# Two-layer graph network: mean aggregation, attention with running maximum, residual normalization

A Trainium2 kernel in Tile, and a series of changes to it. Each change is traced through the code, then its result is given.

The kernel projects the nodes in seven groups of seven blocks (`n0`), then walks 196 groups of four edge columns (`e0`), gathering source rows, adding the edge product from TensorE and scattering sums into four DRAM tables with an accumulating DMA. After normalization (`n1`) a second edge pass (`e1`) gathers `xl_t` rows and running rows from `run_t`, updates a running maximum and weighted sums, and scatters the rows back. An equality matrix `eq` merges edges of one column that share a destination, and `put_i` sends all but the first of them to spare rows. `n2` combines the tables, applies the layer-wide normalization and the residual, and writes `out`. Tile derives every semaphore from the accesses to tiles, DRAM tables included, and a slot is reused only after all accessors of its earlier tile are done.

## The inputs

The reference program's inputs, by name, type and shape:

~~~text
x: float32 [6250, 128]
src: int32 [100000]
dst: int32 [100000]
edge_attr_64: float32 [100000, 64]
L0_gnn_W_edge: float32 [64, 128]
L0_gnn_W_ne: float32 [256, 128]
L0_gnn_b_ne: float32 [128]
L0_gnn_W_self: float32 [128, 128]
L0_gnn_b_self: float32 [128]
L1_gnn_w_l: float32 [128, 128]
L1_gnn_b_l: float32 [128]
L1_gnn_w_r: float32 [128, 128]
L1_gnn_b_r: float32 [128]
L1_gnn_att: float32 [4, 32]
L1_gnn_bias: float32 [128]
L1_gnn_ln_w: float32 [128]
L1_gnn_ln_b: float32 [128]
~~~

## The kernel

This version passes the check below.

~~~python
from contextlib import ExitStack
import concourse.bass as bass
import concourse.tile as tile
from concourse import mybir
from concourse.masks import make_identity
from concourse._compat import with_exitstack
F32 = mybir.dt.float32
I32 = mybir.dt.int32
AF = mybir.ActivationFunctionType
OP = mybir.AluOpType
AX = mybir.AxisListType
P = 128
N = 6250
E = 100000
D = 128
DE = 64
H, C = 4, 32
SLOPE = 0.2
EPS = 1e-5
NB = -(-N // P)
NP = NB * P
TAIL = N - (NB - 1) * P
BG = 7
NG = NB // BG
G = 4
CH = 16
T = 784
LAST = E - (P - 1) * T
K0 = G
K1 = 3 * G
RA, RB = 2, 4
W0 = D + 1
HW = C + 1
WX = D
WM = WX + H
W1 = WM + H * HW
NR = NP + P
BIG = 1e30
@with_exitstack
def gnn_resnorm(
    ctx: ExitStack,
    tc: tile.TileContext,
    x, src, dst, ea, w_edge, w_ne, b_ne, w_self, b_self,
    w_l, b_l, w_r, b_r, att, bias, ln_w, ln_b, out,
):
    nc = tc.nc
    PSUM = bass.MemoryType.PSUM
    const = ctx.enter_context(tc.tile_pool(name="const", bufs=1))
    dram = ctx.enter_context(tc.tile_pool(name="dram", bufs=1, space=bass.MemoryType.DRAM))
    xw_t = dram.tile([NP, D], F32, name="xw_t")
    xl_t = dram.tile([NP, D], F32, name="xl_t")
    sum_t = [dram.tile([NR, W0], F32, name=f"sum_t{k}") for k in range(K0)]
    run_t = [dram.tile([NR, W1], F32, name=f"run_t{k}") for k in range(K1)]
    def blocks(t, c0, c1, g):
        return t[g * BG * P:(g + 1) * BG * P, c0:c1].rearrange("(b p) d -> p b d", p=P)
    ident = const.tile([P, P], F32, name="ident")
    make_identity(nc, ident)
    ones = const.tile([P, P], F32, name="ones")
    nc.vector.memset(ones, 1.0)
    before = const.tile([P, P], F32, name="before")
    nc.gpsimd.affine_select(out=before, in_=ones, pattern=[[-1, P]], compare_op=OP.is_gt, fill=0.0,
                            base=0, channel_multiplier=1)
    valid = const.tile([P, 1], F32, name="valid")
    nc.gpsimd.affine_select(out=valid, in_=ones[:, 0:1], pattern=[[0, 1]], compare_op=OP.is_gt, fill=0.0,
                            base=TAIL, channel_multiplier=-1)
    spare = const.tile([P, 1], F32, name="spare")
    nc.gpsimd.iota(spare, pattern=[[0, 1]], base=NP, channel_multiplier=1,
                   allow_small_or_imprecise_dtypes=True)
    def row(ap, n):
        t = const.tile([P, n], F32, name=f"row_{ap.tensor.name}")
        nc.sync.dma_start(t, bass.AP(tensor=ap.tensor, offset=ap.offset, ap=[[0, P], [1, n]]))
        return t
    def edges_of(name, ap, fill):
        t = const.tile([P, T], I32, name=name)
        nc.vector.memset(t, fill)
        for p0, p1 in ((0, 112), (112, P - 1)):
            nc.sync.dma_start(t[p0:p1], ap[p0 * T:p1 * T].rearrange("(p t) -> p t", t=T))
        nc.sync.dma_start(t[P - 1:P, 0:LAST], ap[(P - 1) * T:E].rearrange("(p t) -> p t", p=1))
        return t
    src_i = edges_of("src_i", src, 0)
    dst_i = edges_of("dst_i", dst, N)
    dst_f = const.tile([P, T], F32, name="dst_f")
    nc.vector.tensor_copy(dst_f, dst_i)
    dst_s = const.tile([P, T], F32, name="dst_s")
    nc.vector.tensor_scalar(dst_s, dst_f, spare, None, op0=OP.subtract)
    put_i = const.tile([P, T], I32, name="put_i")
    wc = const.tile([P, 2 * D], F32, name="wc")
    w_xs = const.tile([P, 2 * D], F32, name="w_xs")
    b_xs = const.tile([P, 2 * D], F32, name="b_xs")
    w_lr = const.tile([P, 2 * D], F32, name="w_lr")
    b_lr = const.tile([P, 2 * D], F32, name="b_lr")
    nc.sync.dma_start(w_xs[:, 0:D], w_ne[0:D, :])
    nc.sync.dma_start(w_xs[:, D:], w_self)
    nc.scalar.dma_start(w_lr[:, 0:D], w_l)
    nc.scalar.dma_start(w_lr[:, D:], w_r)
    for t, k, v in ((b_xs, 0, b_ne), (b_xs, 1, b_self), (b_lr, 0, b_l), (b_lr, 1, b_r)):
        nc.scalar.dma_start(t[:, k * D:(k + 1) * D], bass.AP(tensor=v.tensor, offset=v.offset, ap=[[0, P], [1, D]]))
    att_b, bias_b, lnw_b, lnb_b = (row(v, D) for v in (att, bias, ln_w, ln_b))
    lself = const.tile([P, NB, H], F32, name="lself")
    x1 = const.tile([P, NB, D], F32, name="x1")
    def over(t, n):
        return t.unsqueeze(1).to_broadcast([P, n, t.shape[1]])
    def normed(pool, y, z):
        st = pool.tile([P, BG, nc.vector.BN_STATS_DIM], F32, name="ln_st")
        mv = pool.tile([P, BG, nc.vector.BN_AGGR_DIM], F32, name="ln_mv")
        for b in range(BG):
            nc.vector.bn_stats(st[:, b, :], y[:, b, :])
            nc.vector.bn_aggr(mv[:, b, :], st[:, b, :])
        rs = pool.tile([P, BG], F32, name="ln_rs")
        nc.vector.tensor_scalar(rs, mv[:, :, 1], EPS, None, op0=OP.add)
        nc.scalar.activation(rs, rs, AF.Sqrt)
        nc.vector.reciprocal(rs, rs)
        for b in range(BG):
            nc.vector.tensor_scalar(z[:, b, :], y[:, b, :], mv[:, b, 0:1], rs[:, b:b + 1],
                                    op0=OP.subtract, op1=OP.mult)
    with tc.tile_pool(name="n0", bufs=2) as pool, tc.tile_pool(name="n0p", bufs=2, space=PSUM) as ps:
        zero = pool.tile([P, NR // P * W0], F32, name="zero", bufs=1)
        nc.gpsimd.memset(zero, 0.0)
        for t in sum_t:
            nc.scalar.dma_start(t.rearrange("(p r) d -> p (r d)", p=P), zero)
        we2 = pool.tile([P, D], F32, name="we2", bufs=1)
        wn2 = pool.tile([P, D], F32, name="wn2", bufs=1)
        nc.sync.dma_start(we2[0:DE], w_edge)
        nc.sync.dma_start(we2[DE:], w_edge)
        nc.sync.dma_start(wn2, w_ne[D:, :])
        pt = ps.tile([P, 2, D], F32, name="pt")
        nc.tensor.transpose(pt[:, 0, :], we2, ident)
        weT = pool.tile([P, D], F32, name="weT", bufs=1)
        nc.vector.tensor_copy(weT, pt[:, 0, :])
        pw = ps.tile([P, 2 * D], F32, name="pw")
        nc.tensor.matmul(pw[:, 0:D], weT, wn2, start=True, stop=True)
        nc.vector.memset(wc, 0.0)
        nc.vector.tensor_copy(wc[0:DE, 0:D], pw[0:DE, 0:D])
        nc.vector.tensor_copy(wc[DE:, D:], pw[DE:, 0:D])
        for g in range(NG):
            xb = pool.tile([P, BG, D], F32, name="xb")
            b0 = g * BG
            if g < NG - 1:
                nc.sync.dma_start(xb, x[b0 * P:(b0 + BG) * P, :].rearrange("(b p) d -> p b d", p=P))
            else:
                nc.vector.memset(xb[:, BG - 1, :], 0.0)
                nc.sync.dma_start(xb[:, 0:BG - 1, :],
                                  x[b0 * P:(NB - 1) * P, :].rearrange("(b p) d -> p b d", p=P))
                nc.sync.dma_start(xb[0:TAIL, BG - 1, :], x[(NB - 1) * P:, :])
            xw = pool.tile([P, BG, D], F32, name="xw")
            for b in range(BG):
                pt = ps.tile([P, 2, D], F32, name="pt")
                nc.tensor.transpose(pt[:, 0, :], xb[:, b, :], ident)
                xT = pool.tile([P, D], F32, name="xT")
                nc.scalar.copy(xT, pt[:, 0, :])
                pw = ps.tile([P, 2 * D], F32, name="pw")
                nc.tensor.matmul(pw, xT, w_xs, start=True, stop=True)
                nc.vector.tensor_add(xw[:, b, :], pw[:, 0:D], b_xs[:, 0:D])
                nc.vector.tensor_add(x1[:, b0 + b, :], pw[:, D:], b_xs[:, D:])
            nc.vector.tensor_add(x1[:, b0:b0 + BG, :], x1[:, b0:b0 + BG, :], xb)
            nc.sync.dma_start(blocks(xw_t, 0, D, g), xw)
    def same(ps, pool, g):
        pd = ps.tile([P, G, P], F32, name="pd", bufs=2)
        for j in range(G):
            t = g * G + j
            nc.tensor.transpose(pd[:, j, :], dst_f[:, t:t + 1].to_broadcast([P, P]), ident)
        eq = pool.tile([P, G, P], F32, name="eq")
        nc.vector.tensor_tensor(eq, pd, dst_f[:, g * G:(g + 1) * G].unsqueeze(2).to_broadcast([P, G, P]),
                                op=OP.is_equal)
        return eq
    def gather(to, table, index, t):
        nc.gpsimd.indirect_dma_start(
            out=to, out_offset=None, in_=table[0:NP, :],
            in_offset=bass.IndirectOffsetOnAxis(ap=index[:, t:t + 1], axis=0))
    with tc.tile_pool(name="e0", bufs=3) as pool, tc.tile_pool(name="e0p", bufs=2, space=PSUM) as ps:
        msgs = []
        for i in range(3):
            m = pool.tile([P, G, W0], F32, name=f"msg{i}", bufs=1)
            nc.vector.memset(m[:, :, D:], 1.0)
            msgs.append(m)
        EF, XG = {}, {}
        def load_edges(c):
            f = EF[c] = pool.tile([P, CH, DE], F32, name="ef")
            t0 = c * CH
            v = ea[0:(P - 1) * T, :].rearrange("(p t) d -> p t d", t=T)
            for p0, p1 in ((0, 112), (112, P - 1)):
                nc.sync.dma_start(f[p0:p1], v[p0:p1, t0:t0 + CH, :])
            e0 = (P - 1) * T + t0 if t0 < LAST else t0
            nc.sync.dma_start(f[P - 1:P], ea[e0:e0 + CH, :].rearrange("(p t) d -> p t d", p=1))
        def gather0(g):
            XG[g] = pool.tile([P, G, D], F32, name="xg", bufs=4)
            for j in range(G):
                gather(XG[g][:, j, :], xw_t, src_i, g * G + j)
        assert LAST % CH == 0 and CH % G == 0 and T % CH == 0
        ahead = 2
        for c in range(2):
            load_edges(c)
        for g in range(ahead):
            gather0(g)
        for g in range(T // G):
            c, o = divmod(g * G, CH)
            if o == 0 and c + 2 < T // CH:
                load_edges(c + 2)
            if g + ahead < T // G:
                gather0(g + ahead)
            eq = same(ps, pool, g)
            cnt = pool.tile([P, G], F32, name="cnt")
            tmp = pool.tile([P, G, P], F32, name="tmp")
            nc.vector.tensor_tensor(tmp, eq, over(before, G), op=OP.mult)
            nc.vector.tensor_reduce(cnt, tmp, AX.X, OP.add)
            first = pool.tile([P, G], F32, name="first")
            nc.vector.scalar_tensor_tensor(first, cnt, 0.0, dst_s[:, g * G:(g + 1) * G],
                                           op0=OP.is_equal, op1=OP.mult)
            nc.vector.tensor_scalar(put_i[:, g * G:(g + 1) * G], first, spare, None, op0=OP.add)
            pt = ps.tile([P, G // 2, P], F32, name="pt")
            for a in range(G // 2):
                nc.tensor.transpose(pt[:, a, :], EF[c][:, o + 2 * a:o + 2 * a + 2, :], ident)
            fT = pool.tile([P, G // 2, P], F32, name="fT")
            nc.scalar.copy(fT, pt)
            ph = ps.tile([P, G, D], F32, name="ph")
            for a in range(G // 2):
                nc.tensor.matmul(ph[:, 2 * a:2 * a + 2, :], fT[:, a, :], wc, start=True, stop=True)
            xg = XG.pop(g)
            nc.vector.tensor_add(xg, ph, xg)
            msg = msgs[g % 3]
            nc.scalar.activation(msg[:, :, 0:D], xg, AF.Relu)
            rows = pool.tile([P, G, W0], F32, name="rows")
            for a in range(G // 2):
                pa = ps.tile([P, 2, W0], F32, name="pa")
                for b in range(2):
                    nc.tensor.matmul(pa[:, b, :], eq[:, 2 * a + b, :], msg[:, 2 * a + b, :], start=True, stop=True)
                nc.scalar.copy(rows[:, 2 * a:2 * a + 2, :], pa)
            for j in range(G):
                t = g * G + j
                nc.gpsimd.indirect_dma_start(
                    out=sum_t[j][:, :], out_offset=bass.IndirectOffsetOnAxis(ap=put_i[:, t:t + 1], axis=0),
                    in_=rows[:, j, :], in_offset=None, compute_op=OP.add)
    late = ctx.enter_context(tc.tile_pool(name="late", bufs=1))
    xl = late.tile([P, NB, D], F32, name="xl")
    with tc.tile_pool(name="n1", bufs=2) as pool, tc.tile_pool(name="n1p", bufs=2, space=PSUM) as ps:
        for g in range(NG):
            b0 = g * BG
            s = pool.tile([P, K0, BG, W0], F32, name="s")
            for k in range(K0):
                (nc.sync, nc.scalar)[k % 2].dma_start(s[:, k], blocks(sum_t[k], 0, W0, g))
            nc.vector.tensor_add(s[:, 0:2], s[:, 0:2], s[:, 2:4])
            nc.vector.tensor_add(s[:, 0], s[:, 0], s[:, 1])
            rc = pool.tile([P, BG], F32, name="rc")
            nc.vector.tensor_scalar(rc, s[:, 0, :, D], 1.0, None, op0=OP.max)
            nc.vector.reciprocal(rc, rc)
            y = pool.tile([P, BG, D], F32, name="y")
            nc.vector.tensor_tensor(y, s[:, 0, :, 0:D], rc.unsqueeze(2).to_broadcast([P, BG, D]), op=OP.mult)
            nc.vector.tensor_add(y, y, x1[:, b0:b0 + BG, :])
            normed(pool, y, x1[:, b0:b0 + BG, :])
            r = pool.tile([P, BG, W1], F32, name="r")
            nc.gpsimd.memset(r[:, :, WM:], 0.0)
            for b in range(BG):
                pt = ps.tile([P, P], F32, name="pt")
                nc.tensor.transpose(pt, x1[:, b0 + b, :], ident)
                xT = pool.tile([P, D], F32, name="xT")
                nc.scalar.copy(xT, pt)
                pw = ps.tile([P, 2 * D], F32, name="pw")
                nc.tensor.matmul(pw, xT, w_lr, start=True, stop=True)
                nc.vector.tensor_add(xl[:, b0 + b, :], pw[:, 0:D], b_lr[:, 0:D])
                nc.vector.tensor_add(r[:, b, 0:D], pw[:, D:], b_lr[:, D:])
            nc.vector.tensor_add(y, xl[:, b0:b0 + BG, :], r[:, :, 0:D])
            nc.vector.scalar_tensor_tensor(y, y, SLOPE, y, op0=OP.mult, op1=OP.max)
            nc.vector.tensor_tensor(y, y, over(att_b, BG), op=OP.mult)
            nc.vector.tensor_reduce(lself[:, b0:b0 + BG, :], y.rearrange("p b (h c) -> p b h c", h=H), AX.X, OP.add)
            nc.scalar.copy(r[:, :, WX:WM], lself[:, b0:b0 + BG, :])
            nc.sync.dma_start(blocks(xl_t, 0, D, g), xl[:, b0:b0 + BG, :])
            for k in range(K1):
                (nc.sync, nc.scalar)[k % 2].dma_start(blocks(run_t[k], 0, W1, g), r)
    with tc.tile_pool(name="e1", bufs=3) as pool, tc.tile_pool(name="e1s", bufs=2) as pool2, \
            tc.tile_pool(name="e1p", bufs=1, space=PSUM) as ps:
        XG, RG = {}, {}
        def gather_xl(g):
            XG[g] = pool.tile([P, G, D], F32, name="xg", bufs=RB)
            for j in range(G):
                gather(XG[g][:, j, :], xl_t, src_i, g * G + j)
        def gather_run(g):
            RG[g] = pool.tile([P, G, W1], F32, name="rg", bufs=RB)
            for j in range(G):
                t = g * G + j
                gather(RG[g][:, j, :], run_t[t % K1], dst_i, t)
        for g in range(RA):
            gather_xl(g)
            gather_run(g)
        for g in range(T // G):
            if g + RA < T // G:
                gather_xl(g + RA)
            xg, r = XG.pop(g), RG.pop(g)
            e = pool2.tile([P, G, D], F32, name="e")
            nc.vector.tensor_add(e, xg, r[:, :, 0:D])
            nc.vector.scalar_tensor_tensor(e, e, SLOPE, e, op0=OP.mult, op1=OP.max)
            nc.vector.tensor_tensor(e, e, over(att_b, G), op=OP.mult)
            lg = pool2.tile([P, G, H], F32, name="lg")
            nc.vector.tensor_reduce(lg, e.rearrange("p g (h c) -> p g h c", h=H), AX.X, OP.add)
            eq = same(ps, pool2, g)
            pen = pool2.tile([P, G, P], F32, name="pen")
            nc.vector.tensor_scalar(pen, eq, 1.0, BIG, op0=OP.subtract, op1=OP.mult)
            mx = pool2.tile([P, G, H], F32, name="mx")
            for j in range(G):
                pb = ps.tile([P, H, P], F32, name="pb", bufs=4)
                for h in range(H):
                    nc.tensor.transpose(pb[:, h, :], lg[:, j, h:h + 1].to_broadcast([P, P]), ident)
                ml = pool2.tile([P, H, P], F32, name="ml")
                nc.vector.tensor_tensor(ml, pb, over(pen[:, j, :], H), op=OP.add)
                nc.vector.tensor_reduce(mx[:, j, :], ml, AX.X, OP.max)
            nc.vector.tensor_tensor(mx, mx, r[:, :, WX:WM], op=OP.max)
            w = pool2.tile([P, G, 2, H], F32, name="w")
            nc.vector.tensor_sub(w[:, :, 0, :], lg, mx)
            nc.vector.tensor_sub(w[:, :, 1, :], r[:, :, WX:WM], mx)
            nc.scalar.activation(w, w, AF.Exp)
            v = pool2.tile([P, G, H, HW], F32, name="v")
            nc.scalar.copy(v[:, :, :, 0], w[:, :, 0, :])
            nc.vector.tensor_tensor(v[:, :, :, 1:], xg.rearrange("p g (h c) -> p g h c", h=H),
                                    w[:, :, 0, :].unsqueeze(3).to_broadcast([P, G, H, C]), op=OP.mult)
            nc.scalar.copy(r[:, :, WX:WM], mx)
            rh = r[:, :, WM:].rearrange("p g (h c) -> p g h c", h=H)
            nc.vector.tensor_tensor(rh, rh, w[:, :, 1, :].unsqueeze(3).to_broadcast([P, G, H, HW]), op=OP.mult)
            for a in range(G // 2):
                pa = ps.tile([P, 2, H * HW], F32, name="pa", bufs=2)
                for b in range(2):
                    j = 2 * a + b
                    nc.tensor.matmul(pa[:, b, :], eq[:, j, :], v[:, j].rearrange("p h c -> p (h c)"),
                                     start=True, stop=True)
                rr = r[:, 2 * a:2 * a + 2, WM:]
                nc.vector.tensor_add(rr, pa, rr)
            for j in range(G):
                t = g * G + j
                nc.gpsimd.indirect_dma_start(
                    out=run_t[t % K1][:, :], out_offset=bass.IndirectOffsetOnAxis(ap=put_i[:, t:t + 1], axis=0),
                    in_=r[:, j, :], in_offset=None)
            if g + RA < T // G:
                gather_run(g + RA)
    with tc.tile_pool(name="n2", bufs=2) as pool, tc.tile_pool(name="n2p", bufs=1, space=PSUM) as ps:
        part = pool.tile([P, NG], F32, name="part", bufs=1)
        for g in range(NG):
            b0 = g * BG
            bs = slice(b0, b0 + BG)
            s = pool.tile([P, K1, BG, W1 - WX], F32, name="s")
            for k in range(K1):
                (nc.sync, nc.scalar)[k % 2].dma_start(s[:, k], blocks(run_t[k], WX, W1, g))
            m = pool.tile([P, BG, H], F32, name="m")
            nc.vector.tensor_tensor(m, lself[:, bs, :], s[:, 0, :, 0:H], op=OP.max)
            for k in range(1, K1):
                nc.vector.tensor_tensor(m, m, s[:, k, :, 0:H], op=OP.max)
            f = pool.tile([P, K1 + 1, BG, H], F32, name="f")
            for k in range(K1):
                nc.vector.tensor_sub(f[:, k], s[:, k, :, 0:H], m)
            nc.vector.tensor_sub(f[:, K1], lself[:, bs, :], m)
            nc.scalar.activation(f, f, AF.Exp)
            a = pool.tile([P, BG, H, HW], F32, name="a")
            nc.scalar.copy(a[:, :, :, 0], f[:, K1])
            nc.vector.tensor_tensor(a[:, :, :, 1:], xl[:, bs, :].rearrange("p b (h c) -> p b h c", h=H),
                                    f[:, K1].unsqueeze(3).to_broadcast([P, BG, H, C]), op=OP.mult)
            for k in range(K1):
                sk = s[:, k, :, H:].rearrange("p b (h c) -> p b h c", h=H)
                nc.vector.tensor_tensor(sk, sk, f[:, k].unsqueeze(3).to_broadcast([P, BG, H, HW]), op=OP.mult)
                nc.vector.tensor_add(a, a, sk)
            rc = pool.tile([P, BG, H], F32, name="rc")
            nc.vector.reciprocal(rc, a[:, :, :, 0])
            nc.vector.tensor_tensor(xl[:, bs, :].rearrange("p b (h c) -> p b h c", h=H), a[:, :, :, 1:],
                                    rc.unsqueeze(3).to_broadcast([P, BG, H, C]), op=OP.mult)
            nc.vector.tensor_add(xl[:, bs, :], xl[:, bs, :], over(bias_b, BG))
            if g == NG - 1:
                nc.vector.tensor_scalar(xl[:, NB - 1, :], xl[:, NB - 1, :], valid, None, op0=OP.mult)
            nc.vector.tensor_reduce(part[:, g:g + 1], xl[:, bs, :], AX.XY, OP.add)
        def total(parts, scale):
            one = pool.tile([P, 1], F32, name="one")
            nc.vector.tensor_reduce(one, parts, AX.X, OP.add)
            p = ps.tile([P, 1], F32, name="tot")
            nc.tensor.matmul(p, ones, one, start=True, stop=True)
            r = pool.tile([P, 1], F32, name="mean")
            nc.vector.tensor_scalar(r, p, scale, None, op0=OP.mult)
            return r
        mean = total(part, 1.0 / (N * D))
        sq = pool.tile([P, NG], F32, name="sq", bufs=1)
        for g in range(NG):
            bs = slice(g * BG, (g + 1) * BG)
            nc.vector.tensor_scalar(xl[:, bs, :], xl[:, bs, :], mean, None, op0=OP.subtract)
            if g == NG - 1:
                nc.vector.tensor_scalar(xl[:, NB - 1, :], xl[:, NB - 1, :], valid, None, op0=OP.mult)
            y = pool.tile([P, BG, D], F32, name="y")
            nc.scalar.activation(y, xl[:, bs, :], AF.Square, accum_out=sq[:, g:g + 1])
        inv = total(sq, 1.0 / (N * D))
        nc.scalar.activation(inv, inv, AF.Sqrt)
        nc.vector.tensor_scalar(inv, inv, EPS, None, op0=OP.add)
        nc.vector.reciprocal(inv, inv)
        wn = pool.tile([P, D], F32, name="wn", bufs=1)
        nc.vector.tensor_scalar(wn, lnw_b, inv, None, op0=OP.mult)
        for g in range(NG):
            b0 = g * BG
            bs = slice(b0, b0 + BG)
            y = pool.tile([P, BG, D], F32, name="y")
            nc.vector.tensor_tensor(y, xl[:, bs, :], over(wn, BG), op=OP.mult)
            nc.vector.tensor_add(y, y, over(lnb_b, BG))
            nc.vector.tensor_add(y, y, x1[:, bs, :])
            z = pool.tile([P, BG, D], F32, name="z")
            normed(pool, y, z)
            if g < NG - 1:
                nc.sync.dma_start(out[b0 * P:(b0 + BG) * P, :].rearrange("(b p) d -> p b d", p=P), z)
            else:
                nc.sync.dma_start(out[b0 * P:(NB - 1) * P, :].rearrange("(b p) d -> p b d", p=P), z[:, 0:BG - 1, :])
                nc.sync.dma_start(out[(NB - 1) * P:, :], z[0:TAIL, BG - 1, :])
_INS = ["x", "src", "dst", "edge_attr_64", "L0_gnn_W_edge", "L0_gnn_W_ne", "L0_gnn_b_ne", "L0_gnn_W_self",
        "L0_gnn_b_self", "L1_gnn_w_l", "L1_gnn_b_l", "L1_gnn_w_r", "L1_gnn_b_r", "L1_gnn_att", "L1_gnn_bias",
        "L1_gnn_ln_w", "L1_gnn_ln_b"]
_OUTS = [((N, D), "float32")]
def kernel(**inputs):
    import numpy as _np
    import concourse.bacc as _bacc
    import concourse.tile as _tile
    from concourse import mybir as _mybir
    from concourse.bass_utils import run_bass_kernel_spmd as _run
    nc = _bacc.Bacc("TRN2", target_bir_lowering=False, num_devices=1)
    arrays, args = {}, []
    for name in _INS:
        a = _np.ascontiguousarray(inputs[name])
        arrays[f"in_{name}_dram"] = a
        args.append(nc.dram_tensor(f"in_{name}_dram", a.shape, _mybir.dt.from_np(a.dtype), kind="ExternalInput").ap())
    for i, (shape, dtype) in enumerate(_OUTS):
        dt = _mybir.dt.from_np(_np.dtype(dtype))
        args.append(nc.dram_tensor(f"out_{i}_dram", shape, dt, kind="ExternalOutput").ap())
    with _tile.TileContext(nc) as tc:
        gnn_resnorm(tc, *args)
    r = _run(nc, [arrays], core_ids=[0])
    got = tuple(r.results[0][f"out_{i}_dram"] for i in range(len(_OUTS)))
    return got[0]
~~~

## The check

Each version is built for the chip and then run in the instruction-level simulator with its race detector on. The run must end, and the outputs must be finite and agree with the reference within bounds. A version can fail by a data race (a PSUM bank conflict among them), a semaphore race, a deadlock, NaN or inf, wrong values, a read of memory that it has not written, or a refusal by the build. The simulator fills memory that was never written with NaN and refuses most reads of bytes that still belong to an earlier tile. Tile gives a tile its slot at its first write; tiles of one tag take their slots in the order in which the code first writes them, while other ready work may be reordered; a deadlock over slots is found when the kernel is built.

## Change 1, to the kernel above

~~~diff
--- before.py
+++ after.py
@@ -315,7 +315,7 @@
             rh = r[:, :, WM:].rearrange("p g (h c) -> p g h c", h=H)
             nc.vector.tensor_tensor(rh, rh, w[:, :, 1, :].unsqueeze(3).to_broadcast([P, G, H, HW]), op=OP.mult)
             for a in range(G // 2):
-                pa = ps.tile([P, 2, H * HW], F32, name="pa", bufs=2)
+                pa = ps.tile([P, 2, H * HW], F32, name="pa", bufs=3)
                 for b in range(2):
                     j = 2 * a + b
                     nc.tensor.matmul(pa[:, b, :], eq[:, j, :], v[:, j].rearrange("p h c -> p (h c)"),
@@ -327,8 +327,8 @@
                 nc.gpsimd.indirect_dma_start(
                     out=run_t[t % K1][:, :], out_offset=bass.IndirectOffsetOnAxis(ap=put_i[:, t:t + 1], axis=0),
                     in_=r[:, j, :], in_offset=None)
-            if g + RA < T // G:
-                gather_run(g + RA)
+            if g + 2 < T // G:
+                gather_run(g + 2)
     with tc.tile_pool(name="n2", bufs=2) as pool, tc.tile_pool(name="n2p", bufs=1, space=PSUM) as ps:
         part = pool.tile([P, NG], F32, name="part", bufs=1)
         for g in range(NG):
~~~

In `e1p` the `pa` tag goes from two PSUM slots to three, and the refill of `RG` is written as `gather_run(g + 2)` instead of through `RA`. Two things are to be checked: whether the slots of `pd`, `pb` and `pa` in `e1p` together fit in the eight PSUM banks, and whether `gather_run` still fills each `RG[g]` exactly once before its `RG.pop(g)`.

`e1p` serves three tags. `pd` is `[P, G, P]` in fp32, 4 × 128 × 4 = 2048 bytes per partition, with `bufs=2`. `pb` is `[P, H, P]`, also 2048 bytes, with `bufs=4`. `pa` is `[P, 2, H * HW]`, 2 × 132 × 4 = 1056 bytes, and a PSUM slot is padded to a whole bank, so each `pa` slot costs one bank too. The sum is 2 + 4 + 3 = 9 banks. The Trainium skill's page on PSUM gives eight banks per partition. The pools `n0p`, `e0p` and `n1p` are closed by then, so all eight are free, and nine slots still do not fit.

`RA` is 2, so `g + 2` names the same group as `g + RA`. The loop before the main one fills `RG[0]` and `RG[1]`. Trips 0 to 193 fill `RG[2]` to `RG[195]`, one per trip, each two trips before its `RG.pop(g)`. That place holds.

The PSUM count decides: the pool `e1p` cannot be placed, so the kernel is not built.

Verdict: the build refuses it.

Result: the version was refused by the build.

~~~text
ValueError: Not enough space for pool "e1p" with 18 kb per partition, max_allocated=0 in MemoryType.PSUM. There was 8 banks left
  Pool allocated at kernel.py:270
  line 422, in kernel: gnn_resnorm(tc, *args)
~~~

## Change 2, to the kernel above

~~~diff
--- before.py
+++ after.py
@@ -27,8 +27,7 @@
 T = 784
 LAST = E - (P - 1) * T
 K0 = G
-K1 = 3 * G
-RA, RB = 2, 4
+K1 = 2 * G
 W0 = D + 1
 HW = C + 1
 WX = D
@@ -84,7 +83,7 @@
     dst_s = const.tile([P, T], F32, name="dst_s")
     nc.vector.tensor_scalar(dst_s, dst_f, spare, None, op0=OP.subtract)
     put_i = const.tile([P, T], I32, name="put_i")
-    wc = const.tile([P, 2 * D], F32, name="wc")
+    wc = const.tile([P, D], F32, name="wc")
     w_xs = const.tile([P, 2 * D], F32, name="w_xs")
     b_xs = const.tile([P, 2 * D], F32, name="b_xs")
     w_lr = const.tile([P, 2 * D], F32, name="w_lr")
@@ -129,9 +128,7 @@
         nc.vector.tensor_copy(weT, pt[:, 0, :])
         pw = ps.tile([P, 2 * D], F32, name="pw")
         nc.tensor.matmul(pw[:, 0:D], weT, wn2, start=True, stop=True)
-        nc.vector.memset(wc, 0.0)
-        nc.vector.tensor_copy(wc[0:DE, 0:D], pw[0:DE, 0:D])
-        nc.vector.tensor_copy(wc[DE:, D:], pw[DE:, 0:D])
+        nc.vector.tensor_copy(wc, pw[:, 0:D])
         for g in range(NG):
             xb = pool.tile([P, BG, D], F32, name="xb")
             b0 = g * BG
@@ -155,7 +152,7 @@
             nc.vector.tensor_add(x1[:, b0:b0 + BG, :], x1[:, b0:b0 + BG, :], xb)
             nc.sync.dma_start(blocks(xw_t, 0, D, g), xw)
     def same(ps, pool, g):
-        pd = ps.tile([P, G, P], F32, name="pd", bufs=2)
+        pd = ps.tile([P, G, P], F32, name="pd")
         for j in range(G):
             t = g * G + j
             nc.tensor.transpose(pd[:, j, :], dst_f[:, t:t + 1].to_broadcast([P, P]), ident)
@@ -165,7 +162,7 @@
         return eq
     def gather(to, table, index, t):
         nc.gpsimd.indirect_dma_start(
-            out=to, out_offset=None, in_=table[0:NP, :],
+            out=to, out_offset=None, in_=table[:, :],
             in_offset=bass.IndirectOffsetOnAxis(ap=index[:, t:t + 1], axis=0))
     with tc.tile_pool(name="e0", bufs=3) as pool, tc.tile_pool(name="e0p", bufs=2, space=PSUM) as ps:
         msgs = []
@@ -213,8 +210,9 @@
             fT = pool.tile([P, G // 2, P], F32, name="fT")
             nc.scalar.copy(fT, pt)
             ph = ps.tile([P, G, D], F32, name="ph")
-            for a in range(G // 2):
-                nc.tensor.matmul(ph[:, 2 * a:2 * a + 2, :], fT[:, a, :], wc, start=True, stop=True)
+            for j in range(G):
+                s = slice((j % 2) * DE, (j % 2 + 1) * DE)
+                nc.tensor.matmul(ph[:, j, :], fT[s, j // 2, :], wc[s, :], start=True, stop=True)
             xg = XG.pop(g)
             nc.vector.tensor_add(xg, ph, xg)
             msg = msgs[g % 3]
@@ -270,20 +268,20 @@
             tc.tile_pool(name="e1p", bufs=1, space=PSUM) as ps:
         XG, RG = {}, {}
         def gather_xl(g):
-            XG[g] = pool.tile([P, G, D], F32, name="xg", bufs=RB)
+            XG[g] = pool.tile([P, G, D], F32, name="xg", bufs=4)
             for j in range(G):
                 gather(XG[g][:, j, :], xl_t, src_i, g * G + j)
         def gather_run(g):
-            RG[g] = pool.tile([P, G, W1], F32, name="rg", bufs=RB)
+            RG[g] = pool.tile([P, G, W1], F32, name="rg")
             for j in range(G):
                 t = g * G + j
                 gather(RG[g][:, j, :], run_t[t % K1], dst_i, t)
-        for g in range(RA):
+        for g in range(2):
             gather_xl(g)
             gather_run(g)
         for g in range(T // G):
-            if g + RA < T // G:
-                gather_xl(g + RA)
+            if g + 2 < T // G:
+                gather_xl(g + 2)
             xg, r = XG.pop(g), RG.pop(g)
             e = pool2.tile([P, G, D], F32, name="e")
             nc.vector.tensor_add(e, xg, r[:, :, 0:D])
@@ -296,7 +294,7 @@
             nc.vector.tensor_scalar(pen, eq, 1.0, BIG, op0=OP.subtract, op1=OP.mult)
             mx = pool2.tile([P, G, H], F32, name="mx")
             for j in range(G):
-                pb = ps.tile([P, H, P], F32, name="pb", bufs=4)
+                pb = ps.tile([P, H, P], F32, name="pb", bufs=3)
                 for h in range(H):
                     nc.tensor.transpose(pb[:, h, :], lg[:, j, h:h + 1].to_broadcast([P, P]), ident)
                 ml = pool2.tile([P, H, P], F32, name="ml")
@@ -315,7 +313,7 @@
             rh = r[:, :, WM:].rearrange("p g (h c) -> p g h c", h=H)
             nc.vector.tensor_tensor(rh, rh, w[:, :, 1, :].unsqueeze(3).to_broadcast([P, G, H, HW]), op=OP.mult)
             for a in range(G // 2):
-                pa = ps.tile([P, 2, H * HW], F32, name="pa", bufs=2)
+                pa = ps.tile([P, 2, H * HW], F32, name="pa", bufs=3)
                 for b in range(2):
                     j = 2 * a + b
                     nc.tensor.matmul(pa[:, b, :], eq[:, j, :], v[:, j].rearrange("p h c -> p (h c)"),
@@ -327,8 +325,8 @@
                 nc.gpsimd.indirect_dma_start(
                     out=run_t[t % K1][:, :], out_offset=bass.IndirectOffsetOnAxis(ap=put_i[:, t:t + 1], axis=0),
                     in_=r[:, j, :], in_offset=None)
-            if g + RA < T // G:
-                gather_run(g + RA)
+            if g + 2 < T // G:
+                gather_run(g + 2)
     with tc.tile_pool(name="n2", bufs=2) as pool, tc.tile_pool(name="n2p", bufs=1, space=PSUM) as ps:
         part = pool.tile([P, NG], F32, name="part", bufs=1)
         for g in range(NG):
~~~

The running tables drop to `2 * G`, several buffer counts change, gathers name `table[:, :]`, and `wc` becomes one `D`-wide block multiplied half by half for each `j`. Two things are to be checked: whether each slice `s` of `fT` and `wc` yields the full edge product for `ph[:, j, :]`, and whether `gather_run(g + 2)` reads `run_t[t % K1]` only after group `g` scatters there.

`we2` holds `w_edge` in partitions 0 to 63 and again in 64 to 127, so `pw[:, 0:D]`, copied into `wc`, carries the same product in both halves. `fT[:, a, :]` has the 64 features of edge slot `2 * a` below and of slot `2 * a + 1` above. Each slice therefore gives the full product, 128 columns wide.

The landing place is `ph`, 4 × 128 × 4 = 2048 bytes, one bank. The operands start at partition 0 for `j = 0` and at partition 64 for `j = 1`: two row tiles, each writing all 128 partitions of that bank. The first waits for the copy into `fT`; the second follows with no wait on the first. The Trainium skill's page on PSUM says different row tiles cannot write one bank at the same time and that software must synchronize them. Disjoint columns do not separate them.

With `K1 = 8`, group `g + 2` uses group `g`'s tables, and `gather_run(g + 2)` is written after those scatters, so it waits for them. The race in `ph` comes earlier, in `e0`.

Verdict: it fails with a data race.

Result: the version failed with a data race.

~~~text
PsumBankConflict: PSUM bank conflict (core 0): PE WRITE(ph_662) and the earlier PE WRITE(ph_662) both use PSUM bank 4, partitions 0-31, and nothing orders them: the earlier instruction is PE instruction #125 and engine PE is only synchronized with PE instructions through #122. PSUM collision: two Tensor Engine matmuls from different row tiles (stationary operands at SBUF partitions 0 and 64, tiling mode 64x128) write the same PSUM bank quadrant (partitions 0-127 and 0-127) without ordering. The PE array runs different row tiles of one tiling mode concurrently; on trn2 this is NRT error 1004 (PSUM_COLLISION) at 4 or more fp32 columns per matmul and silently wrong sums at 1-2 columns. Order the two with a semaphore wait, or put them on different banks. (neuron-cc's scheduler fences such pairs, in a pass concourse does not run; Tile serializes the accesses to each PSUM bank.)
[cut]
~~~

## Change 3, to the kernel above

~~~diff
--- before.py
+++ after.py
@@ -27,8 +27,7 @@
 T = 784
 LAST = E - (P - 1) * T
 K0 = G
-K1 = 3 * G
-RA, RB = 2, 4
+K1 = 2 * G
 W0 = D + 1
 HW = C + 1
 WX = D
@@ -155,7 +154,7 @@
             nc.vector.tensor_add(x1[:, b0:b0 + BG, :], x1[:, b0:b0 + BG, :], xb)
             nc.sync.dma_start(blocks(xw_t, 0, D, g), xw)
     def same(ps, pool, g):
-        pd = ps.tile([P, G, P], F32, name="pd", bufs=2)
+        pd = ps.tile([P, G, P], F32, name="pd")
         for j in range(G):
             t = g * G + j
             nc.tensor.transpose(pd[:, j, :], dst_f[:, t:t + 1].to_broadcast([P, P]), ident)
@@ -270,20 +269,20 @@
             tc.tile_pool(name="e1p", bufs=1, space=PSUM) as ps:
         XG, RG = {}, {}
         def gather_xl(g):
-            XG[g] = pool.tile([P, G, D], F32, name="xg", bufs=RB)
+            XG[g] = pool.tile([P, G, D], F32, name="xg", bufs=4)
             for j in range(G):
                 gather(XG[g][:, j, :], xl_t, src_i, g * G + j)
         def gather_run(g):
-            RG[g] = pool.tile([P, G, W1], F32, name="rg", bufs=RB)
+            RG[g] = pool.tile([P, G, W1], F32, name="rg")
             for j in range(G):
                 t = g * G + j
                 gather(RG[g][:, j, :], run_t[t % K1], dst_i, t)
-        for g in range(RA):
+        for g in range(2):
             gather_xl(g)
             gather_run(g)
         for g in range(T // G):
-            if g + RA < T // G:
-                gather_xl(g + RA)
+            if g + 2 < T // G:
+                gather_xl(g + 2)
             xg, r = XG.pop(g), RG.pop(g)
             e = pool2.tile([P, G, D], F32, name="e")
             nc.vector.tensor_add(e, xg, r[:, :, 0:D])
@@ -296,7 +295,7 @@
             nc.vector.tensor_scalar(pen, eq, 1.0, BIG, op0=OP.subtract, op1=OP.mult)
             mx = pool2.tile([P, G, H], F32, name="mx")
             for j in range(G):
-                pb = ps.tile([P, H, P], F32, name="pb", bufs=4)
+                pb = ps.tile([P, H, P], F32, name="pb", bufs=3)
                 for h in range(H):
                     nc.tensor.transpose(pb[:, h, :], lg[:, j, h:h + 1].to_broadcast([P, P]), ident)
                 ml = pool2.tile([P, H, P], F32, name="ml")
@@ -327,8 +326,8 @@
                 nc.gpsimd.indirect_dma_start(
                     out=run_t[t % K1][:, :], out_offset=bass.IndirectOffsetOnAxis(ap=put_i[:, t:t + 1], axis=0),
                     in_=r[:, j, :], in_offset=None)
-            if g + RA < T // G:
-                gather_run(g + RA)
+            if g + 2 < T // G:
+                gather_run(g + 2)
     with tc.tile_pool(name="n2", bufs=2) as pool, tc.tile_pool(name="n2p", bufs=1, space=PSUM) as ps:
         part = pool.tile([P, NG], F32, name="part", bufs=1)
         for g in range(NG):
~~~

`K1` falls from `3 * G` to `2 * G`, literals replace `RA` and `RB`, and `rg`, `pd` and `pb` take smaller buffer counts in the second edge pass. Two things are to be checked: whether `gather_run(g + 2)` reads each `run_t[t % K1]` only after group `g` has scattered into it, and whether the pool's three `rg` slots cover every `RG` tile live at once.

Group `g` covers columns `4g` to `4g + 3`, so with `K1 = 8` its tables are `run_t[(4g + j) % 8]`. Group `g + 1` has the other four tables and group `g + 2` has those of `g` again. The two groups gathered before the loop touch eight different tables. In trip `g` the four scatters are written before `gather_run(g + 2)`, and `run_t` consists of DRAM tiles, so Tile makes that gather wait until the scatters have completed. No update is lost, and `n1` and `n2` loop over the same eight tables.

When `gather_run(g + 2)` is written, tile `r` of group `g` may still feed its scatters, `RG[g + 1]` awaits its pop, and the new tile is the third. Tile `g + 3` takes the slot of `g`, released by scatters that need `put_i`, group `g`'s work and earlier scatters, all written before tile `g + 3`.

In `e1p`, `pd` takes 1 bank, `pb` 3 and `pa` 2, six of eight. Each `pd` and `pb` is freed by one Vector read within its own group.

Verdict: it passes the check.

Result: the version passed the check.

## Change 4, on top of change 3

~~~diff
--- before.py
+++ after.py
@@ -314,7 +314,7 @@
             rh = r[:, :, WM:].rearrange("p g (h c) -> p g h c", h=H)
             nc.vector.tensor_tensor(rh, rh, w[:, :, 1, :].unsqueeze(3).to_broadcast([P, G, H, HW]), op=OP.mult)
             for a in range(G // 2):
-                pa = ps.tile([P, 2, H * HW], F32, name="pa", bufs=2)
+                pa = ps.tile([P, 2, H * HW], F32, name="pa", bufs=3)
                 for b in range(2):
                     j = 2 * a + b
                     nc.tensor.matmul(pa[:, b, :], eq[:, j, :], v[:, j].rearrange("p h c -> p (h c)"),
~~~

The `pa` tag in `e1p` gets three PSUM slots in place of two, with nothing else altered. Two things are to be checked: whether the slots of `pd`, `pb` and `pa` together fit in the eight PSUM banks, and whether each `pa` slot is read by its `tensor_add` into `rr` before a later `pa` takes it.

In the version it starts from, `pd` has no `bufs` argument and takes one slot from `e1p`, which has `bufs=1`. `pb` has `bufs=3`. Each of these tiles is 4 × 128 × 4 = 2048 bytes, one bank. A `pa` tile is 2 × 132 × 4 = 1056 bytes, padded to one bank, and now has three slots. The total is 1 + 3 + 3 = 7 banks out of eight, so the pool fits.

Each `pa` is written by two matmuls, in columns 0 to 131 and 132 to 263, and read once, by `nc.vector.tensor_add(rr, pa, rr)`. Both matmuls have `start=True`; the second clears status bits in the bank but not the finished data of the first. Both contract all 128 partitions of `eq[:, j, :]`, so a single row tile is in use. A group makes two `pa` tiles, and with three slots the fourth tile reuses the first one's slot, and Tile holds its first write until the first tile's `tensor_add` is done. That add needs only its own `pa` and `rr`, never a later `pa`, so the wait always ends.

Verdict: it passes the check.

Result: the version passed the check.

## Change 5, on top of change 4

~~~diff
--- before.py
+++ after.py
@@ -212,8 +212,9 @@
             fT = pool.tile([P, G // 2, P], F32, name="fT")
             nc.scalar.copy(fT, pt)
             ph = ps.tile([P, G, D], F32, name="ph")
-            for a in range(G // 2):
-                nc.tensor.matmul(ph[:, 2 * a:2 * a + 2, :], fT[:, a, :], wc, start=True, stop=True)
+            for j in range(G):
+                s = slice((j % 2) * DE, (j % 2 + 1) * DE)
+                nc.tensor.matmul(ph[:, j, :], fT[s, j // 2, :], wc[s, :], start=True, stop=True)
             xg = XG.pop(g)
             nc.vector.tensor_add(xg, ph, xg)
             msg = msgs[g % 3]
~~~

The two full-height matmuls that fill `ph` become four, one for each `j`, each contracting one 64-partition half of `fT` with the same half of `wc`. Two things are to be checked: whether the width of `wc[s, :]` equals that of `ph[:, j, :]`, and whether the columns of `wc` used for odd `j` hold the edge weights in partitions `DE` and up.

`wc` is still declared `[P, 2 * D]`, 256 columns. The new matmul passes `wc[s, :]`, which cuts the partitions to 64 and keeps all 256 columns. Its output `ph[:, j, :]` is one `D`-wide row of `ph`, 128 columns. The columns of the moving operand must equal those of the output, and 256 is not 128. The call is malformed at `j = 0` of the first edge group.

In `n0`, `wc` is zeroed, then `wc[0:DE, 0:D]` and `wc[DE:, D:]` receive the weights. For odd `j` the slice covers partitions 64 to 127, where columns 0 to 127 are zero and the weights lie in columns 128 to 255. The weights are present there, but in the right half of an operand twice too wide.

A second fault lies in the same loop. Neighbouring `j` use row tiles at partitions 0 and 64 and write the one bank of `ph` with no wait between them, which the Trainium skill's page on PSUM forbids. It would show only in a run, and the width mismatch stops the build first.

Verdict: the build refuses it.

Result: the version was refused by the build.

~~~text
AssertionError: matmul output free dimension mismatch: expected 256 (rhs free dimension), but got 128
  line 422, in kernel: gnn_resnorm(tc, *args)
  line 217, in gnn_resnorm: nc.tensor.matmul(ph[:, j, :], fT[s, j // 2, :], wc[s, :], start=True, stop=True)
~~~
